# A change to a kernel

A Trainium2 kernel in raw Bass. Each change is traced through the code before it is run; then its result is given, and at the end why.

## The inputs

From the reference program:

~~~python
kernel_name = 'mk_gnn_resnorm_d1_gnn_r32_179265'
_drawn_inputs = setup_inputs
def setup_inputs(seed: int=0):
    np.random.seed(seed)
    _w = jnp.asarray
    def _rec_inputs():
        import jax
        import jax.numpy as jnp
        _gk = jax.random.key(seed)
        x = -0.0003713 + 1 * jax.random.normal(jax.random.fold_in(_gk, 1), (3125, 128), jnp.float32)
        src = jax.random.randint(jax.random.fold_in(_gk, 2), (50000,), 0, 3125, jnp.int32)
        dst = jax.random.randint(jax.random.fold_in(_gk, 3), (50000,), 0, 3125, jnp.int32)
        _o = jnp.argsort(dst, stable=True)
        src = src[_o]
        dst = dst[_o]
        return (x, src, dst)
    x, src, dst = _rec_inputs()
    def _L0_gnn_setup():
        import jax, jax.numpy as jnp
        import numpy as np
        N_NODES = 3125
        N_EDGES = 18750
        H = 128
        NUM_STEPS = 5
        key = jax.random.key(seed)
        ks = jax.random.split(key, 8)
        s = 0.05
        return {'x': jax.random.normal(ks[0], (N_NODES, H), dtype=jnp.float32), 'edge_index': jax.random.randint(ks[1], (2, N_EDGES), 0, N_NODES, dtype=jnp.int64), 'W_msg': jax.random.normal(ks[2], (H, H), dtype=jnp.float32) * s, 'b_msg': jax.random.normal(ks[3], (H,), dtype=jnp.float32) * s, 'W_ih': jax.random.normal(ks[4], (3 * H, H), dtype=jnp.float32) * s, 'W_hh': jax.random.normal(ks[5], (3 * H, H), dtype=jnp.float32) * s, 'b_ih': jax.random.normal(ks[6], (3 * H,), dtype=jnp.float32) * s, 'b_hh': jax.random.normal(ks[7], (3 * H,), dtype=jnp.float32) * s}
    _L0_gnn_all = _L0_gnn_setup()
    _L0_gnn_in = {k: v for k, v in _L0_gnn_all.items() if k in ('W_msg', 'b_msg', 'W_ih', 'W_hh', 'b_ih', 'b_hh')}
    del _L0_gnn_all
    return {'x': x, 'src': src, 'dst': dst, 'L0_gnn_W_msg': _L0_gnn_in['W_msg'], 'L0_gnn_b_msg': _L0_gnn_in['b_msg'], 'L0_gnn_W_ih': _L0_gnn_in['W_ih'], 'L0_gnn_W_hh': _L0_gnn_in['W_hh'], 'L0_gnn_b_ih': _L0_gnn_in['b_ih'], 'L0_gnn_b_hh': _L0_gnn_in['b_hh']}
def setup_inputs(seed=0):
    import zlib
    import numpy as np
    out = dict(_drawn_inputs(seed))
    spreads = {}
    factors = {}
    for name, (base, spread) in spreads.items():
        noise = np.random.default_rng([zlib.crc32(name.encode()), seed]).standard_normal(out[name].shape)
        drawn = base * np.exp(spread * noise) if base else spread * noise
        out[name] = jnp.asarray(drawn.astype(out[name].dtype))
    for name, factor in factors.items():
        out[name] = (out[name] * factor).astype(out[name].dtype)
    return out
~~~

## The kernel

This version passes the check below. Parts that the changes do not touch are left out, as marked.

~~~python
from contextlib import ExitStack
import concourse.bass as bass
from concourse import mybir
ALU = mybir.AluOpType
ACT = mybir.ActivationFunctionType
F32 = mybir.dt.float32
F32R = mybir.dt.float32r
F16 = mybir.dt.float16
BF16 = mybir.dt.bfloat16
I32 = mybir.dt.int32
U16 = mybir.dt.uint16
P = 128
H = 128
STEPS = 5
EPS = 1e-5
ROUND = 1.5 * 2.0 ** 23
GROUP = 16
RANGES = P // GROUP
WIN = 384
CHUNKS = WIN // P
REPEAT = 128
BANKS = 8
BANK = 512
PAIR = 2
LAG = 2
COUNT_BANKS = (6, 7)
RING = 3
SLOTS = 4
LINE = 32
R_BANK, Z_BANK, IN_BANK, HN_BANK = 0, 1, 2, 7
AGG_BANKS = (4, 5)
MSG_BANKS = (3, 6)
REST_BANKS = (6, 7)
def gnn_kernel(nc, x, src, dst, w_msg, b_msg, w_ih, w_hh, b_ih, b_hh, out):
    N = x.shape[0]
    E = src.shape[0]
    KT = -(-N // P)
    GT = P // GROUP
    TAIL = N - (KT - 1) * P
    GLAST = -(-TAIL // GROUP)
    KLAST = GLAST * GROUP
    NG = (KT - 1) * GT + GLAST
    SETS = 2
    GS = NG // SETS
    RB = NG * GROUP // RANGES
    HB = RB // 2
    NP = RANGES * RB
    WORDS = NP // 2
    DR = 125
    DW = E // DR
    UNITS = -(-KT // 2)
    BLOCKS = WORDS // BANK
    REST = WORDS - BLOCKS * BANK
    assert GS * SETS == NG and NP == NG * GROUP and NP >= N and DR * DW == E and REST > 0
    assert (KT - 1) % 2 == 0 and 2 * BLOCKS == COUNT_BANKS[0] and 2 * KLAST == P and WIN > 2 * REPEAT
    with ExitStack() as ctx:
        def sb(name, shape, dt):
            return ctx.enter_context(nc.sbuf_tensor(name, shape, dt))
        def sem(name):
            return ctx.enter_context(nc.semaphore(name))
        def lines(size):
            return -(-size // LINE) * LINE
        TILE = WORDS * 4
        AT_PARTS = KT * TILE
        AT_S = AT_PARTS + KT * 2 * H * 4
        STAGE = 2 * GT * HB * 4
        ARENA = lines(nc.sbuf_base)
        def at(name, shape, dt, offset):
            return nc.alloc_sbuf_tensor_at(name, shape, dt, offset=ARENA + offset)
        top = [AT_S]
        def following(name, shape, dt):
            size = 2 if dt in (F16, BF16, U16) else 4
            for n in shape[1:]:
                size *= n
            tensor = at(name, shape, dt, top[0])
            top[0] += lines(size)
            return tensor
        A = at("A", [P, KT, WORDS], F32R, 0)
# ... lines 79 to 104 left out
        def work(name, n):
            tensor = at(name, [P, n], F32, where[0])
            where[0] += lines(n * 4)
            return tensor[:, :]
# ... lines 109 to 116 left out
        def prep(name, n, dt):
            tensor = at(name, [P, n], dt, edge_at[0])
            edge_at[0] += lines(n * 4)
            return tensor[:, :]
# ... lines 121 to 131 left out
        def gen(name, n, dt=F32):
            return prep(name, n, dt)
# ... lines 134 to 152 left out
        small = sb("small", [P, 32], F32)
        assert arena is not None
        PS = ctx.enter_context(nc.psum_tensor("PS", [P, BANKS, BANK], F32))
        bih = small[:, 0:3]
# ... lines 157 to 161 left out
        before = small[0:GS, 13:15]
# ... lines 163 to 168 left out
        start_i = small[0:GS, 25:27].bitcast(I32)
        flag = small[0:1, 27:28].bitcast(I32)
        h_pairs = hT[:, :].rearrange("p (i f s j) -> p i f s j", i=RANGES // 2, f=2, s=2)
        def half(b):
            return h_pairs[:, b // 2, :, b % 2, :]
        def folded(flat):
            return flat.rearrange("p (f j) -> p f j", f=2)
        def words(b):
            return b // 2 * RB, b // 2 * RB + RB
# ... lines 178 to 181 left out
        starts_set, windows_in = sem("starts_set"), [sem("windows_in0"), sem("windows_in1")]
        keys_made, keys_turned, slots_kept, matched_made, matched_summed, flag_set = (
            sem(n) for n in ("keys_made", "keys_turned", "slots_kept", "matched_made", "matched_summed", "flag_set"))
        w_turned, w_kept, x_turned, x_kept = (sem(n) for n in ("w_turned", "w_kept", "x_turned", "x_kept"))
        hots_ready, counted, count_kept = sem("hots_ready"), sem("counted"), sem("count_kept")
# ... lines 187 to 193 left out
        agg_made, agg_kept, rz_made, n_made, rz_ready, n_half, pre_ready, cand_ready, d_made, zd_made = (
            sem(n) for n in ("agg_made", "agg_kept", "rz_made", "n_made", "rz_ready", "n_half", "pre_ready",
                             "cand_ready", "d_made", "zd_made"))
        y_zeroed, x2_in, out_turned, y_made, stats_made, mv_made, std_made, rstd_made, res_made, out_stored, tail_stored = (
            sem(n) for n in ("y_zeroed", "x2_in", "out_turned", "y_made", "stats_made", "mv_made", "std_made",
                             "rstd_made", "res_made", "out_stored", "tail_stored"))
        gs_src_in, gs_idle, gs_consts, gs_rows, gs_msg_made, gs_msg_kept, gs_msg_stored = (
# ... lines 201 to 206 left out
        messages = nc.dram_tensor("messages", (N, H), F32, kind="Internal").ap()
        MU = -(-KT // 4)
        def by_place(nodes, tiles):
            whole = nodes[0:(KT - 1) * P, :].rearrange("(k q c) h -> q c k h", q=GT, c=GROUP)
            pairs = [(whole[q], tiles[q:P:GT, 0:KT - 1, :]) for q in range(GT)]
            for q in range(-(-TAIL // GROUP)):
                n = min(GROUP, TAIL - q * GROUP)
                first_node = (KT - 1) * P + q * GROUP
                pairs.append((nodes[first_node:first_node + n, :], tiles[q:q + GLAST * (n - 1) + 1:GLAST, KT - 1, :]))
            return pairs
        dst_2d = dst.rearrange("(a b) -> a b", b=DW)
        src_2d = src.rearrange("(a b) -> a b", b=DW)
        MOVES = GT + -(-TAIL // GROUP)
        def width(u):
            return min(2, KT - 2 * u)
        def groups(k):
            return GT if k < KT - 1 else GLAST
        def stores(k):
            return 16 * RANGES * (k // 2 + (2 if k == KT - 1 else 1))
        def updates_for(positions):
            return 2 * -(-positions // (2 * RB))
        def unit_needs(u):
            return updates_for(min(2 * P * (u + 1), NP))
        IN_FIRST = {3: (0, 1), 4: (2,), 5: (3, 4), 6: (5,), 7: (6, 7)}
        IN_LAST = range(9)
        AT_TILE = {P // 8 - 4: (9, 10), P // 8 - 2: (11,), P // 8: (12,)}
        def late_units(t):
            return range(8 if t == 1 else 9, UNITS)
        PIECES = UNITS
        BY_ACT = (5, 7, 9, 11)
        def piece(t, b, e):
            return ((t - 1) * (RANGES // 2) + b // 2) * PIECES + e
        def piece_done(t, b, e):
            ours = len(BY_ACT)
            if b == RANGES - 1 and e in BY_ACT:
                return ring_by_act, (t - 1) * ours + BY_ACT.index(e) + 1
            count = ((t - 1) * (RANGES // 2) + b // 2) * PIECES - (t - 1) * ours + e + 1
            if b == RANGES - 1:
                count -= sum(1 for a in BY_ACT if a < e)
            return ring_by_dve, count
        def slot_free(t, b, e):
            order, e_before = divmod(piece(t, b, e) - SLOTS, PIECES)
            if e_before == PIECES - 1:
                return agg_made, 2 * order + 2
            return ring_used, order * (PIECES - 1) + e_before + 1
        def piece_out(t, b, e):
            return ring[:, piece(t, b, e) % SLOTS, 0:width(e), :]
        def piece_in(b, e):
            lo, hi = words(b)
            return A_low[:, 2 * e:2 * e + width(e), lo:hi]
        QUADS = -(-KT // 4)
        EARLY_QUADS = 3
        IN_RANGE = {3: (0,), 5: (1, 2), 7: (3,)}
        def quad(g):
            return range(4 * g, min(4 * g + 4, KT)), (KLAST if 4 * g == KT - 1 else P)
        def msg32(t, u):
            buffer = msg32_first[:, :, :, :] if t == 0 else msg32_later
            return buffer[:, (t * UNITS + u) % 2, :, :]
        def msg_bank(t, u):
            return MSG_BANKS[(t * UNITS + u) % 2]
        block = ctx.enter_context(nc.Block())
        @block.sync
        def _(sp):
            sp.dma_start(dst_rows[0:DR, :], dst_2d).then_inc(dst_in, 16)
            sp.wait_ge(tail_zeroed, 1)
            for nodes, places in by_place(x, x_nodes):
                sp.dma_start(places, nodes).then_inc(x_in, 16)
            sp.wait_ge(flag_set, 1)
            fast = sp.value_load(flag, min_val=0, max_val=1)
            with sp.If(fast == 1):
                for k in range(KT - 1):
                    sp.wait_ge(count_kept, GT * (k + 1))
                    for r in range(RANGES):
                        sp.dma_start(A_words[:, k, r * HB:(r + 1) * HB],
                                     stage[r * GROUP:(r + 1) * GROUP, k % 2, :, :]).then_inc(stored[k % 2], 16)
                sp.wait_ge(count_kept, NG)
                sp.wait_ge(spread_used, (KT - LAG) * BLOCKS)
                for r in range(RANGES):
                    for low in (0, KLAST):
                        sp.dma_start(A_words[low:low + KLAST, KT - 1, r * HB:(r + 1) * HB],
                                     stage[r * GROUP:(r + 1) * GROUP, 0, 0:GLAST, :]).then_inc(stored[0], 16)
                sp.wait_ge(agg_made, (STEPS - 2) * RANGES + 2)
                sp.wait_ge(y_zeroed, 1)
                for nodes, places in by_place(x, y):
                    sp.dma_start(places, nodes).then_inc(x2_in, 16)
            with sp.Else():
                sp.dma_start(g_src[0:DR, :], src_2d).then_inc(gs_src_in, 16)
                with sp.Fori(0, STEPS) as t:
                    sp.wait_ge(gs_msg_kept, t * MU + (MU + 1))
                    for nodes, places in by_place(messages, g_msg):
                        sp.dma_start(nodes, places).then_inc(gs_msg_stored, 16)
                sp.wait_ge(gs_msg_stored, 16 * MOVES * STEPS + 16)
                sp.wait_ge(gs_gates_made, STEPS * RANGES)
                sp.wait_ge(y_zeroed, 1)
                for nodes, places in by_place(x, y):
                    sp.dma_start(places, nodes).then_inc(x2_in, 16)
            early = 4 * EARLY_QUADS
            sp.wait_ge(res_made, early)
            whole = out[0:early * P, :].rearrange("(k q c) h -> q c k h", q=GT, c=GROUP)
            for q in range(GT):
                sp.dma_start(whole[q], res[q:P:GT, 0:early, :]).then_inc(out_stored, 16)
            for k in range(early, KT - 1):
                sp.wait_ge(res_made, k + 1)
                sp.dma_start(out[k * P:(k + 1) * P, :].rearrange("(q c) h -> c q h", q=GT, c=GROUP),
                             res[:, k, :]).then_inc(out_stored, 16)
            sp.wait_ge(out_stored, 16 * (GT + KT - 1 - early))
        @block.gpsimd
        def _(pool):
            nc.gpsimd.memset(x_nodes[:, KT - 1, :], 0.0).then_inc(tail_zeroed, 1)
            nc.gpsimd.iota(thr_row[0:DR, :], pattern=[[GROUP, NG]], base=0, channel_multiplier=0,
                           allow_small_or_imprecise_dtypes=True)
            nc.gpsimd.iota(thr_part, pattern=[[GROUP * GS, SETS]], base=0, channel_multiplier=GROUP,
                           allow_small_or_imprecise_dtypes=True)
            nc.gpsimd.memset(ones, 1.0).then_inc(consts_made, 1)
            nc.gpsimd.memset(ident[:, :], 0.0).then_inc(zeroed, 1)
            pool.wait_ge(zeroed, 1)
            nc.gpsimd.affine_select(out=ident[:, :], in_=ident[:, :], compare_op=ALU.not_equal, fill=1.0,
                                    base=0, pattern=[[-1, P]], channel_multiplier=1).then_inc(consts_made, 1)
            nc.gpsimd.iota(iota_row, pattern=[[1, RB]], base=0, channel_multiplier=0,
                           allow_small_or_imprecise_dtypes=True)
            nc.gpsimd.iota(iota_key.rearrange("p m c -> p (m c)"), pattern=[[1, P], [0, PAIR * CHUNKS]], base=1,
                           channel_multiplier=0, allow_small_or_imprecise_dtypes=True)
            nc.gpsimd.memset(eps, EPS).then_inc(consts_made, 1)
            pool.wait_ge(rows_set, 1)
            for s in range(SETS):
                nc.gpsimd.indirect_dma_start(
                    out=row_of[0:GS, s, :], out_offset=None, in_=dst_2d,
                    in_offset=bass.IndirectOffsetOnAxis(ap=row_i[:, s:s + 1], axis=0)).then_inc(rows_in, 16)
            pool.wait_ge(starts_set, 1)
            for s in range(SETS):
                for data, to in ((dst_2d, win_dst), (src_2d, win_src)):
                    nc.gpsimd.indirect_dma_start(
                        out=to[0:GS, s, :], out_offset=None, in_=data,
                        in_offset=bass.IndirectOffsetOnAxis(ap=start_i[:, s:s + 1], axis=1)).then_inc(windows_in[s], 16)
            pool.wait_ge(flag_set, 1)
            fast = pool.value_load(flag, min_val=0, max_val=1)
            with pool.If(fast == 1):
                pool.wait_ge(agg_made, (STEPS - 2) * RANGES + 2)
                nc.gpsimd.memset(y[:, KT - 1, :], 0.0).then_inc(y_zeroed, 1)
            with pool.Else():
                nc.gpsimd.iota(g_iota, pattern=[[1, NP]], base=0, channel_multiplier=0,
                               allow_small_or_imprecise_dtypes=True)
                nc.gpsimd.memset(g_zero, 0.0).then_inc(gs_consts, 1)
                def hold_wait(n):
                    pool.wait_ge(gs_idle, n)
                    nc.gpsimd.tensor_tensor(g_idle[:, 1:2], g_idle[:, 0:1], g_idle[:, 0:1], ALU.add).then_inc(gs_idle, 1)
                nc.gpsimd.memset(g_idle[:, 0:1], 0.0).then_inc(gs_idle, 1)
                with pool.Fori(0, STEPS) as t:
                    pool.wait_ge(gs_msg_stored, t * (16 * MOVES) + (16 * MOVES + 16))
                    hold_wait(t * (DW + 1) + 1)
                    with pool.Fori(0, DW) as e:
                        pool.wait_ge(gs_index, t * DW + (e + 1))
                        hold_wait(t * (DW + 1) + (e + 2))
                        nc.gpsimd.indirect_dma_start(
                            out=g_edge[0:DR, :], out_offset=None, in_=messages,
                            in_offset=bass.IndirectOffsetOnAxis(ap=g_index[0:DR, :], axis=0)).then_inc(gs_edges_in, 16)
                pool.wait_ge(gs_edges_in, 16 * DW * STEPS)
                pool.wait_ge(gs_gates_made, STEPS * RANGES)
            pool.wait_ge(res_made, KT)
            for nodes, places in by_place(out, res)[GT:]:
                pool.dma_start(nodes, places).then_inc(tail_stored, 16)
            pool.wait_ge(tail_stored, 16 * (MOVES - GT))
        @block.tensor
        def _(pe):
            def message(t, u):
                n_before = t * UNITS + u
                if t > 0:
                    pe.wait_ge(h_ready, (t - 1) * RANGES + unit_needs(u))
                if n_before >= 2:
                    pe.wait_ge(msg32_ready, n_before - 1)
                for k in range(2 * u, 2 * u + width(u)):
                    for side in range(2 if k == KT - 1 else 1):
                        n = KLAST if k == KT - 1 else P
                        mm = pe.matmul(PS[side * n:(side + 1) * n, msg_bank(t, u), k % 2 * H:(k % 2 + 1) * H],
                                       hT[:, k * P:k * P + n], wT[:, 6, :], start=True, stop=True)
                mm.then_inc(msg_made, 1)
            def turn_back(g):
                tiles, n = quad(g)
                if g >= 2:
                    pe.wait_ge(y_made, g - 1)
                for k in tiles:
                    mm = pe.transpose(PS[0:n, MSG_BANKS[g % 2], (k % 4) * P:(k % 4 + 1) * P],
                                      hT[:, k * P:k * P + n], ident[:, :])
                mm.then_inc(out_turned, 1)
            pe.wait_ge(consts_made, 1)
            pe.wait_ge(below_made, 1)
            for s in range(SETS):
                mm = pe.matmul(PS[0:GS, 0, s:s + 1], below[0:DR, s * GS:(s + 1) * GS], ones[0:DR, :],
                               start=True, stop=True)
            mm.then_inc(rows_counted, 1)
            pe.wait_ge(consts_made, 3)
            pe.wait_ge(w_in, 48)
            for g in range(7):
                mm = pe.transpose(PS[:, 6 + g // 4, (g % 4) * P:(g % 4 + 1) * P], w_raw[:, g, :], ident[:, :])
            mm.then_inc(w_turned, 1)
            pe.wait_ge(x_in, 16 * MOVES)
            for k in range(KT):
                b = k // 4
                if k % 4 == 0 and b >= 2:
                    pe.wait_ge(x_kept, b - 1)
                n = KLAST if k == KT - 1 else P
                mm = pe.transpose(PS[:, 4 + b % 2, (k % 4) * P:(k % 4) * P + n], x_nodes[0:n, k, :], ident[0:n, 0:n])
                if k % 4 == 3 or k == KT - 1:
                    mm.then_inc(x_turned, 1)
            pe.wait_ge(w_kept, 1)
            pe.wait_ge(x_kept, -(-KT // 4))
            for u in range(len(MSG_BANKS)):
                message(0, u)
            for s in range(SETS):
                pe.wait_ge(keys_made, s + 1)
                for a, t in enumerate((key, rowin)):
                    for c in range(CHUNKS):
                        mm = pe.transpose(PS[:, (0, 1, 4, 5)[2 * s + a], c * GS:(c + 1) * GS],
                                          t[0:GS, s, c * P:(c + 1) * P], ident[0:GS, 0:GS])
                mm.then_inc(keys_turned, 1)
            pe.wait_ge(matched_made, 1)
            for s in range(SETS):
                mm = pe.matmul(PS[0:1, 7, 0:1], matched[:, s:s + 1], ones[0:GS, :], start=(s == 0), stop=(s == 1))
            mm.then_inc(matched_summed, 1)
            for u in range(len(MSG_BANKS), UNITS):
                message(0, u)
            pe.wait_ge(flag_set, 1)
            fast = pe.value_load(flag, min_val=0, max_val=1)
            with pe.If(fast == 1):
                def count(g):
                    pe.wait_ge(hots_ready, g + 1)
                    if g >= 2:
                        pe.wait_ge(count_kept, g - 1)
                    for c in range(CHUNKS):
                        mm = pe.matmul(PS[:, COUNT_BANKS[g % 2], 0:RB], hot_key[:, g // PAIR % 2, :, g % PAIR * CHUNKS + c],
                                       hot_row[:, g % RING, c, :], start=(c == 0), stop=(c == CHUNKS - 1))
                    mm.then_inc(counted, 1)
                def both_parts(k, bank, n, moving, start=False, stop=False):
                    last = 1 if k == KT - 1 else 2
                    for part in range(last):
                        mm = pe.matmul(PS[:, bank, 0:n], parts[:, k, part, :], moving,
                                       start=start and part == 0, stop=stop and part == last - 1, skip_group_check=True)
                    return mm
                def upper(k, j, stop=False):
                    return both_parts(k, j, BANK, A[:, k, j * BANK:(j + 1) * BANK], start=k == 0, stop=stop)
                def lower(k, j, buffer, stop=False):
                    return both_parts(k, BLOCKS + j, BANK, buffer[:, j, :], start=k == 0, stop=stop)
                def lower_now(k, j):
                    pe.wait_ge(spread_made, k * BLOCKS + j + 1)
                    lower(k, j, spread).then_inc(spread_used, 1)
                pe.wait_ge(parts_ready, UNITS)
                for k in range(KT):
                    for q in range(groups(k)):
                        count(k * GT + q)
                        if k < LAG:
                            continue
                        if q == 0:
                            pe.wait_ge(stored[k % 2], stores(k - LAG))
                        if k < KT - 1:
                            if q < BLOCKS:
                                upper(k - LAG, q)
                            elif q < 2 * BLOCKS:
                                lower_now(k - LAG, q - BLOCKS)
                        else:
                            if q < BLOCKS:
                                upper(k - LAG, q)
                            if 0 < q <= BLOCKS:
                                lower_now(k - LAG, q - 1)
                pe.wait_ge(stored[(KT - 2) % 2], stores(KT - 2))
                for j in range(BLOCKS):
                    upper(KT - 2, j)
                pe.wait_ge(count_kept, NG)
                for k in range(KT - 1):
                    both_parts(k, REST_BANKS[0], REST, A[:, k, BLOCKS * BANK:WORDS], start=k == 0)
                for j in range(BLOCKS):
                    pe.wait_ge(next_made, j + 1)
                    lower(KT - 2, j, spread_next)
                pe.wait_ge(rest_made, 1)
                for k in range(KT - 1):
                    both_parts(k, REST_BANKS[1], REST, spread_rest[:, k, :], start=k == 0)
                pe.wait_ge(stored[0], stores(KT - 1))
                for j in range(BLOCKS):
                    upper(KT - 1, j, stop=True).then_inc(first_made, 1)
                both_parts(KT - 1, REST_BANKS[0], REST, A[:, KT - 1, BLOCKS * BANK:WORDS], stop=True).then_inc(first_made, 1)
                pe.wait_ge(rest_made, 2)
                both_parts(KT - 1, REST_BANKS[1], REST, spread_rest[:, KT - 1, :], stop=True).then_inc(first_made, 1)
                for j in range(BLOCKS):
                    pe.wait_ge(last_made, j + 1)
                    lower(KT - 1, j, spread_last, stop=True).then_inc(first_made, 1)
# ... lines 491 to 604 left out
        def _(act):
# ... lines 606 to 622 left out
            def high_part(t, u):
                w = width(u)
                act.wait_ge(msg32_ready, t * UNITS + u + 1)
                if w == 2:
                    nc.scalar.activation(parts[:, 2 * u:2 * u + 2, 0, :], msg32(t, u), ACT.Copy).then_inc(high_ready, 1)
                else:
                    nc.scalar.activation(parts[0:KLAST, KT - 1, 0, :], msg32(t, u)[0:KLAST, 0, :], ACT.Copy)
                    nc.scalar.activation(parts[KLAST:P, KT - 1, 1, :], msg32(t, u)[KLAST:P, 0, :],
                                         ACT.Copy).then_inc(high_ready, 1)
            def deviation(first_quad, past):
                for g in range(first_quad, past):
                    tiles, n = quad(g)
                    a, z = tiles[0], tiles[-1] + 1
                    act.wait_ge(mv_made, z)
                    last = nc.scalar.activation(std[0:n, a:z, 0], mv[0:n, a:z, 1], ACT.Sqrt, bias=eps[0:n, :])
                    last.then_inc(std_made, 1)
            def keep_slots(s):
                act.wait_ge(keys_turned, s + 1)
                nc.scalar.activation(
                    keyT[:, s * GS * CHUNKS:(s + 1) * GS * CHUNKS].rearrange("p (g c) -> p c g", c=CHUNKS),
                    PS[:, (0, 4)[s], 0:CHUNKS * GS].rearrange("p (c g) -> p c g", c=CHUNKS),
                    ACT.Copy).then_inc(slots_kept, 1)
                nc.scalar.activation(
                    rowT[s][:, :].rearrange("p (g c) -> p c g", c=CHUNKS),
                    PS[:, (1, 5)[s], 0:CHUNKS * GS].rearrange("p (c g) -> p c g", c=CHUNKS),
                    ACT.Copy).then_inc(slots_kept, 1)
# ... lines 649 to 652 left out
            act.wait_ge(consts_made, 3)
            act.wait_ge(flag_set, 1)
            fast = act.value_load(flag, min_val=0, max_val=1)
            with act.If(fast == 1):
                def keep_count(k, q):
                    g = k * GT + q
                    act.wait_ge(counted, g + 1)
                    nc.scalar.activation(stage_high[:, k % 2, q, :], PS[:, COUNT_BANKS[g % 2], 0:HB], ACT.Copy)
                    nc.scalar.activation(stage_low[:, k % 2, q, :], PS[:, COUNT_BANKS[g % 2], HB:RB],
                                         ACT.Copy).then_inc(count_kept, 1)
                def spread_block(k, j):
                    if k:
                        act.wait_ge(spread_used, (k - 1) * BLOCKS + j + 1)
                    nc.scalar.activation(spread[:, j, :], A_low[:, k, j * BANK:(j + 1) * BANK],
                                         ACT.Copy).then_inc(spread_made, 1)
# ... lines 668 to 683 left out
                def keep_agg(t, b):
                    done = (t - 1) * RANGES + b
                    act.wait_ge(agg_made, done + 1)
                    act.wait_ge(n_made, done + RANGES - 1)
                    nc.scalar.activation(agg[b % 2], PS[:, AGG_BANKS[b % 2], 0:RB], ACT.Copy).then_inc(agg_kept, 1)
                def sigmoids(t, b):
                    done = t * RANGES + b
                    act.wait_ge(rz_made, done + 1)
                    if done:
                        act.wait_ge(n_half, done)
                    nc.scalar.activation(gate_r, PS[:, R_BANK, 0:RB], ACT.Sigmoid, bias=brz[:, 0:1])
                    if done >= 2:
                        act.wait_ge(zd_made, done - 1)
                    nc.scalar.activation(gate_z[b % 2], PS[:, Z_BANK, 0:RB], ACT.Sigmoid, bias=brz[:, 1:2]).then_inc(rz_ready, 1)
                def candidate(t, b):
                    done = t * RANGES + b
                    act.wait_ge(pre_ready, done + 1)
                    if done:
                        act.wait_ge(h_ready, done)
                    nc.scalar.activation(cand, pre_n, ACT.Tanh, bias=bih[:, 2:3]).then_inc(cand_ready, 1)
                def expand(t, b, e):
                    act.wait_ge(*slot_free(t, b, e))
                    nc.scalar.activation(piece_out(t, b, e), piece_in(b, e), ACT.Copy).then_inc(ring_by_act, 1)
# ... lines 707 to 738 left out
                    step(t)
                deviation(EARLY_QUADS, QUADS)
            with act.Else():
                act.sem_inc(h_ready, RANGES)
                with act.Fori(0, STEPS) as t:
                    act.wait_ge(gs_summed, t + 1)
                    last = nc.scalar.activation(g_agg.rearrange("p (r c) -> p r c", r=RANGES), PS[:, :, 0:RB], ACT.Copy)
                    last.then_inc(gs_agg_kept, 1)
                    for b in range(RANGES):
                        act.wait_ge(gs_gates_made, t * RANGES + (b + 1))
                        nc.scalar.activation(gate_r, PS[:, 2, 0:RB], ACT.Sigmoid, bias=brz[:, 0:1])
                        nc.scalar.activation(gate_z[0], PS[:, 3, 0:RB], ACT.Sigmoid, bias=brz[:, 1:2]).then_inc(gs_rz_ready, 1)
                        act.wait_ge(gs_pre_ready, t * RANGES + (b + 1))
                        nc.scalar.activation(cand, pre_n, ACT.Tanh, bias=bih[:, 2:3]).then_inc(gs_cand_ready, 1)
                deviation(0, QUADS)
        @block.vector
        def _(dve):
            order = [0]
            def link(ins):
                order[0] += 1
                ins.then_inc(prep_chain, 1)
                dve.wait_ge(prep_chain, order[0])
            dve.wait_ge(dst_in, 16)
            link(nc.vector.tensor_copy(first_dst, dst_rows[0:DR, 0:1]))
            def message(t, u):
                w = width(u)
                n_before = t * UNITS + u
                dve.wait_ge(msg_made, n_before + 1)
                if n_before >= 2:
                    dve.wait_ge(parts_ready, n_before - 1)
                nc.vector.tensor_tensor(msg32(t, u)[:, 0:w, :],
                                        PS[:, msg_bank(t, u), 0:w * H].rearrange("p (k h) -> p k h", k=w),
                                        bmsg[:, :].unsqueeze(1).to_broadcast([P, w, H]),
                                        ALU.add).then_inc(msg32_ready, 1)
            def low_part(t, u):
                dve.wait_ge(high_ready, t * UNITS + u + 1)
                if width(u) == 2:
                    nc.vector.tensor_tensor(parts[:, 2 * u:2 * u + 2, 1, :], msg32(t, u),
                                            parts_f32[:, 2 * u:2 * u + 2, 0, :], ALU.subtract).then_inc(parts_ready, 1)
                else:
                    nc.vector.tensor_tensor(parts[KLAST:P, KT - 1, 0, :], msg32(t, u)[KLAST:P, 0, :],
                                            parts_f32[KLAST:P, KT - 1, 1, :], ALU.subtract).then_inc(parts_ready, 1)
            def both(t, units):
                for u in units:
                    if u == units[0]:
                        message(t, u)
                    if u < units[-1]:
                        message(t, u + 1)
                    low_part(t, u)
            def statistics(g):
                tiles, n = quad(g)
                a, z = tiles[0], tiles[-1] + 1
                dve.wait_ge(x2_in, 16 * MOVES)
                dve.wait_ge(out_turned, g + 1)
                nc.vector.tensor_tensor(y[0:n, a:z, :], y[0:n, a:z, :],
                                        PS[0:n, MSG_BANKS[g % 2], 0:(z - a) * P].rearrange("p (k h) -> p k h", h=P),
                                        ALU.add).then_inc(y_made, 1)
                dve.wait_ge(y_made, g + 1)
                for k in tiles:
                    last = nc.vector.bn_stats(stats[0:n, k, :], y[0:n, k, :])
                last.then_inc(stats_made, 1)
                dve.wait_ge(stats_made, g + 1)
                for k in tiles:
                    nc.vector.bn_aggr(mv[0:n, k, :], stats[0:n, k, :]).then_inc(mv_made, 1)
            def norm(first_quad, past):
                for g in range(first_quad, past):
                    tiles, n = quad(g)
                    a, z = tiles[0], tiles[-1] + 1
                    dve.wait_ge(std_made, g + 1)
                    nc.vector.reciprocal(rstd[0:n, a:z, 0], std[0:n, a:z, 0]).then_inc(rstd_made, 1)
                dve.wait_ge(rstd_made, past)
                for g in range(first_quad, past):
                    tiles, n = quad(g)
                    for k in tiles:
                        nc.vector.tensor_scalar(res[0:n, k, :], y[0:n, k, :], mv[0:n, k, 0:1], rstd[0:n, k, 0:1],
                                                ALU.subtract, ALU.mult).then_inc(res_made, 1)
            dve.wait_ge(consts_made, 1)
            nc.vector.tensor_scalar(below[0:DR, :], thr_row[0:DR, :], first_dst, None, ALU.is_gt).then_inc(below_made, 1)
            dve.wait_ge(rows_counted, 1)
            link(nc.vector.tensor_scalar(row_f, PS[0:GS, 0, 0:SETS], -1.0, 0.0, ALU.add, ALU.max))
            nc.vector.tensor_copy(row_i, row_f).then_inc(rows_set, 1)
            dve.wait_ge(b_in, 48)
            nc.vector.tensor_tensor(brz, bih[:, 0:2], bhh[:, 0:2], ALU.add)
            dve.wait_ge(rows_in, 32)
            for s in range(SETS):
                last = nc.vector.tensor_scalar(key[0:GS, :, :].rearrange("p s w -> p (s w)")[:, 0:DW], row_of[0:GS, s, :],
                                               thr_part[:, s:s + 1], 0.0, ALU.is_lt, ALU.add,
                                               accum_out=before[:, s:s + 1])
                link(last)
            link(nc.vector.scalar_tensor_tensor(out=start_f, in0=row_f, scalar=float(DW), in1=before,
                                                op0=ALU.mult, op1=ALU.add))
            nc.vector.tensor_scalar(start_i, start_f, float(E - WIN), None, ALU.min).then_inc(starts_set, 1)
            for s in range(SETS):
                v2 = rng[0:GS, s, :]
                d, r, k, v, a, w = (t[0:GS, s, :] for t in (win_dst, win_src, key, valid, rng, rowin))
                r2, r3 = place_c[0:GS, :], place_q[0:GS, :]
                dve.wait_ge(windows_in[s], 32)
                link(nc.vector.tensor_scalar(k, d, thr_part[:, s:s + 1], None, ALU.subtract))
                link(nc.vector.tensor_scalar(v, k, 0.0, None, ALU.is_ge))
                link(nc.vector.scalar_tensor_tensor(out=v, in0=k, scalar=float(GROUP), in1=v, op0=ALU.is_lt,
                                                    op1=ALU.mult, accum_out=matched[:, s:s + 1]))
                link(nc.vector.tensor_scalar(r2, r, GROUP - 1, None, ALU.bitwise_and))
                link(nc.vector.tensor_scalar(r3, r, 4, GT - 1, ALU.logical_shift_right, ALU.bitwise_and))
                link(nc.vector.scalar_tensor_tensor(out=w, in0=r2, scalar=float(GT - 1), in1=r, op0=ALU.mult, op1=ALU.add))
                link(nc.vector.scalar_tensor_tensor(out=w, in0=r3, scalar=-float(GROUP - 1), in1=w, op0=ALU.mult,
                                                    op1=ALU.add))
                link(nc.vector.scalar_tensor_tensor(out=v2, in0=r, scalar=float((KT - 1) * P), in1=r2, op0=ALU.is_ge,
                                                    op1=ALU.mult))
                link(nc.vector.scalar_tensor_tensor(out=w, in0=v2, scalar=-float(GT - GLAST), in1=w, op0=ALU.mult,
                                                    op1=ALU.add))
                link(nc.vector.tensor_scalar(a, w, -(RB - 1) / 2, 1.0 / RB, ALU.add, ALU.mult))
                link(nc.vector.tensor_scalar(a, a, ROUND, None, ALU.add))
                link(nc.vector.tensor_scalar(a, a, ROUND, None, ALU.subtract))
                link(nc.vector.scalar_tensor_tensor(out=w, in0=a, scalar=-float(RB), in1=w, op0=ALU.mult, op1=ALU.add))
                link(nc.vector.scalar_tensor_tensor(out=k, in0=a, scalar=float(GROUP), in1=k, op0=ALU.mult, op1=ALU.add))
                last = nc.vector.scalar_tensor_tensor(out=k, in0=k, scalar=1.0, in1=v, op0=ALU.add, op1=ALU.mult)
                last.then_inc(keys_made, 1)
                dve.wait_ge(keys_made, s + 1)
            for s in range(SETS):
                link(nc.vector.scalar_tensor_tensor(out=rng[0:GS, s, 0:WIN - REPEAT], in0=win_dst[0:GS, s, REPEAT:WIN],
                                                    scalar=0.0, in1=win_dst[0:GS, s, 0:WIN - REPEAT], op0=ALU.add,
                                                    op1=ALU.is_equal, accum_out=repeats[:, s:s + 1]))
            nc.vector.tensor_tensor(matched, matched, repeats, ALU.subtract).then_inc(matched_made, 1)
            both(0, range(UNITS // 2))
            dve.wait_ge(matched_summed, 1)
            nc.vector.tensor_scalar(flag, PS[0:1, 7, 0:1], float(E), None, ALU.is_equal).then_inc(flag_set, 1)
            both(0, range(UNITS // 2, UNITS))
            dve.wait_ge(slots_kept, 2 * SETS)
            dve.wait_ge(x_kept, -(-KT // 4))
            dve.wait_ge(consts_made, 3)
            dve.wait_ge(flag_set, 1)
            fast = dve.value_load(flag, min_val=0, max_val=1)
            with dve.If(fast == 1):
                def one_hots(g):
                    if g >= RING:
                        dve.wait_ge(counted, g - RING + 1)
                    if g % PAIR == 0:
                        nc.vector.tensor_tensor(
                            hot_key[:, g // PAIR % 2, :, :], iota_key,
                            keyT[:, g * CHUNKS:(g + PAIR) * CHUNKS].unsqueeze(1).to_broadcast([P, P, PAIR * CHUNKS]),
                            ALU.is_equal)
                    column = g % GS * CHUNKS
                    for c in range(CHUNKS):
                        last = nc.vector.tensor_scalar(hot_row[:, g % RING, c, :], iota_row,
                                                       rowT[g // GS][:, column + c:column + c + 1], None, ALU.is_equal)
                    last.then_inc(hots_ready, 1)
                for g in range(NG):
                    one_hots(g)
                dve.wait_ge(counted, NG)
                dve.wait_ge(stored[1], stores(KT - 2))
                for j in range(BLOCKS):
                    nc.vector.tensor_copy(spread_next[:, j, :], A_low[:, KT - 2, j * BANK:(j + 1) * BANK]).then_inc(next_made, 1)
                nc.vector.tensor_copy(spread_rest[:, 0:KT - 1, :], A_low[:, 0:KT - 1, BLOCKS * BANK:WORDS]).then_inc(rest_made, 1)
                dve.wait_ge(stored[0], stores(KT - 1))
                nc.vector.tensor_copy(spread_rest[:, KT - 1, :], A_low[:, KT - 1, BLOCKS * BANK:WORDS]).then_inc(rest_made, 1)
                for which, lo, hi, bank, ready in ((0, BANK, 2 * BANK, 1, 2), (0, BLOCKS * BANK, WORDS, REST_BANKS[0], 4),
                                                   (1, BLOCKS * BANK, WORDS, REST_BANKS[1], 5),
                                                   (1, BANK, 2 * BANK, BLOCKS + 1, 7)):
                    dve.wait_ge(first_made, ready)
                    nc.vector.tensor_copy(first[:, which, lo:hi], PS[:, bank, 0:hi - lo]).then_inc(kept_by_dve, 1)
                def before_tanh(t, b):
                    done = t * RANGES + b
                    dve.wait_ge(n_made, done + 1)
                    dve.wait_ge(rz_ready, done + 1)
                    if done:
                        dve.wait_ge(cand_ready, done)
                    nc.vector.scalar_tensor_tensor(out=pre_n, in0=PS[:, HN_BANK, 0:RB], scalar=bhh[:, 2:3], in1=gate_r,
                                                   op0=ALU.add, op1=ALU.mult).then_inc(n_half, 1)
                    dve.wait_ge(n_half, done + 1)
                    nc.vector.tensor_tensor(pre_n, PS[:, IN_BANK, 0:RB], pre_n, ALU.add).then_inc(pre_ready, 1)
                def less_cand(t, b):
                    dve.wait_ge(cand_ready, t * RANGES + b + 1)
                    nc.vector.tensor_tensor(folded(diff), half(b), folded(cand), ALU.subtract).then_inc(d_made, 1)
                def times_z(t, b):
                    dve.wait_ge(d_made, t * RANGES + b + 1)
                    nc.vector.tensor_tensor(diff, gate_z[b % 2], diff, ALU.mult).then_inc(zd_made, 1)
                def new_h(t, b):
                    dve.wait_ge(zd_made, t * RANGES + b + 1)
                    nc.vector.tensor_tensor(half(b), folded(cand), folded(diff), ALU.add).then_inc(h_ready, 1)
                def after_tanh(t, b):
                    less_cand(t, b)
                    times_z(t, b)
                    new_h(t, b)
                def expand(t, b, pieces):
                    for e in pieces:
                        if piece(t, b, e) >= SLOTS:
                            dve.wait_ge(*slot_free(t, b, e))
                        nc.vector.tensor_copy(piece_out(t, b, e), piece_in(b, e)).then_inc(ring_by_dve, 1)
                for b in range(RANGES):
                    before_tanh(0, b)
                    for u in IN_FIRST.get(b, ()):
                        message(1, u)
                    after_tanh(0, b)
                    for u in IN_FIRST.get(b, ()):
                        low_part(1, u)
                def step(t):
                    last = t == STEPS - 1
                    both(t, late_units(t))
                    expand(t, 1, range(0 if t == 1 else 3, SLOTS))
                    for b in range(1, RANGES - 1):
                        if b % 2 == 0:
                            expand(t, b + 1, range(SLOTS))
                        else:
                            expand(t, b, range(SLOTS, 10))
                        before_tanh(t, b - 1)
                        if b % 2:
                            expand(t, b, range(10, PIECES))
                        after_tanh(t, b - 1)
                        if last:
                            for g in IN_RANGE.get(b, ()):
                                statistics(g)
                    b = RANGES - 1
                    if last:
                        norm(0, EARLY_QUADS)
                        expand(t, b, (4, 6, 8))
                        before_tanh(t, b - 1)
                        expand(t, b, (10, 12))
                        after_tanh(t, b - 1)
                        statistics(3)
                    else:
                        for e, firsts, seconds in ((4, (0,), ()), (6, (1,), (0,)), (8, (2,), (1,))):
                            expand(t, b, (e,))
                            for u in firsts:
                                message(t + 1, u)
                            for u in seconds:
                                low_part(t + 1, u)
                        for u in (3, 4):
                            message(t + 1, u)
                            low_part(t + 1, u - 1)
                        low_part(t + 1, 4)
                        before_tanh(t, b - 1)
                        expand(t, b, (10,))
                        message(t + 1, 5)
                        expand(t, b, (12,))
                        message(t + 1, 6)
                        low_part(t + 1, 5)
                        less_cand(t, b - 1)
                        message(t + 1, 7)
                        low_part(t + 1, 6)
                        times_z(t, b - 1)
                        message(t + 1, 8)
                        low_part(t + 1, 7)
                        new_h(t, b - 1)
                        low_part(t + 1, 8)
                        expand(t + 1, 1, range(3))
                    before_tanh(t, b)
                    after_tanh(t, b)
                for t in range(1, STEPS):
                    step(t)
                for g in range(4, QUADS):
                    statistics(g)
                norm(EARLY_QUADS, QUADS)
            with dve.Else():
                dve.wait_ge(gs_src_in, 16)
                nc.vector.tensor_scalar(g_c[0:DR, :], g_src[0:DR, :], GROUP - 1, None, ALU.bitwise_and)
                nc.vector.tensor_scalar(g_q[0:DR, :], g_src[0:DR, :], 4, GT - 1, ALU.logical_shift_right,
                                        ALU.bitwise_and).then_inc(gs_rows, 1)
                dve.wait_ge(gs_rows, 1)
                nc.vector.scalar_tensor_tensor(out=g_row[0:DR, :], in0=g_c[0:DR, :], scalar=float(GT - 1),
                                               in1=g_src[0:DR, :], op0=ALU.mult, op1=ALU.add).then_inc(gs_rows, 1)
                dve.wait_ge(gs_rows, 2)
                nc.vector.scalar_tensor_tensor(out=g_row[0:DR, :], in0=g_q[0:DR, :], scalar=-float(GROUP - 1),
                                               in1=g_row[0:DR, :], op0=ALU.mult, op1=ALU.add).then_inc(gs_rows, 1)
                nc.vector.scalar_tensor_tensor(out=g_last[0:DR, :], in0=g_src[0:DR, :], scalar=float((KT - 1) * P),
                                               in1=g_c[0:DR, :], op0=ALU.is_ge, op1=ALU.mult).then_inc(gs_rows, 1)
                dve.wait_ge(gs_rows, 4)
                nc.vector.scalar_tensor_tensor(out=g_row[0:DR, :], in0=g_last[0:DR, :], scalar=-float(GT - GLAST),
                                               in1=g_row[0:DR, :], op0=ALU.mult, op1=ALU.add).then_inc(gs_rows, 1)
                dve.wait_ge(gs_rows, 5)
# ... lines 1008 to 1011 left out
                with dve.Fori(0, STEPS) as t:
# ... lines 1013 to 1022 left out
                    with dve.Fori(0, DW) as e:
                        dve.wait_ge(gs_used, t * DW + (e + 1))
                        nc.vector.tensor_copy(g_index[0:DR, :], dst_rows[0:DR, bass.ds(e, 1)]).then_inc(gs_index, 1)
                        nc.vector.tensor_scalar(g_hot[0:DR, :], g_iota[0:DR, :], g_row[0:DR, bass.ds(e, 1)], None,
                                                ALU.is_equal).then_inc(gs_hot, 1)
                    for b in range(RANGES):
                        c = t * RANGES
# ... lines 1030 to 1044 left out
_INS = ['x', 'src', 'dst', 'L0_gnn_W_msg', 'L0_gnn_b_msg', 'L0_gnn_W_ih', 'L0_gnn_W_hh', 'L0_gnn_b_ih', 'L0_gnn_b_hh']
def kernel(**inputs):
# ... lines 1047 to 1052 left out
    for name in _INS:
        a = _np.ascontiguousarray(inputs[name])
        arrays[f"in_{name}"] = a
        args.append(nc.dram_tensor(f"in_{name}", a.shape, _mybir.dt.from_np(a.dtype), kind="ExternalInput").ap())
    args.append(nc.dram_tensor("out", inputs['x'].shape, _mybir.dt.float32, kind="ExternalOutput").ap())
# ... lines 1058 to 1061 left out
~~~

## The check

Each version is built for the chip and then run in the instruction-level simulator with its race detector on. The run must end, and the outputs must be finite and agree with the reference within bounds. A version can fail by a data race, a semaphore race, a deadlock, NaN or inf, wrong values, a read of memory that it has not written, or a refusal by the build. The simulator fills memory that was never written with NaN and refuses most reads of bytes that still belong to an earlier tile. The race detector takes semaphore waits and drains, with what follows from them, as order. Queue order serves between TensorE's matmuls and transposes, except in the row-tile case below; on another engine it does not order a compute instruction's write after an earlier compute instruction's read, whatever the distance. It also counts as data races, when nothing orders them, two engines on one PSUM bank and 32-partition quadrant, reads included; two matmuls from different row tiles of one tiling mode into one bank and quadrant; and two Pool instructions in which different Q7 cores both read or both write the same 16 partitions, the cores being counted from each operand's start partition. A wait on an engine's compute instruction covers its earlier compute instructions. Most reads of SBUF or PSUM bytes last written under another tensor's name are refused, padding included.

## Change 1, to the kernel above

~~~diff
--- before.py
+++ after.py
@@ -362,6 +362,7 @@
                             in_offset=bass.IndirectOffsetOnAxis(ap=g_index[0:DR, :], axis=0)).then_inc(gs_edges_in, 16)
                 pool.wait_ge(gs_edges_in, 16 * DW * STEPS)
                 pool.wait_ge(gs_gates_made, STEPS * RANGES)
+                nc.gpsimd.memset(y[:, KT - 1, :], 0.0).then_inc(y_zeroed, 1)
             pool.wait_ge(res_made, KT)
             for nodes, places in by_place(out, res)[GT:]:
                 pool.dma_start(nodes, places).then_inc(tail_stored, 16)
@@ -861,7 +862,7 @@
             nc.vector.tensor_tensor(matched, matched, repeats, ALU.subtract).then_inc(matched_made, 1)
             both(0, range(UNITS // 2))
             dve.wait_ge(matched_summed, 1)
-            nc.vector.tensor_scalar(flag, PS[0:1, 7, 0:1], float(E), None, ALU.is_equal).then_inc(flag_set, 1)
+            nc.vector.tensor_scalar(flag, PS[0:1, 7, 0:1], float(E+1), None, ALU.is_equal).then_inc(flag_set, 1)
             both(0, range(UNITS // 2, UNITS))
             dve.wait_ge(slots_kept, 2 * SETS)
             dve.wait_ge(x_kept, -(-KT // 4))
~~~

### Trace

1. The diff has two hunks.
   - Hunk 1 appends `nc.gpsimd.memset(y[:, KT - 1, :], 0.0).then_inc(y_zeroed, 1)` to the Pool `Else`. It touches y tile 24 (128 partitions by 128 fp32) and the semaphore `y_zeroed`.
   - Hunk 2 compares `PS[0:1, 7, 0:1]` with `float(E+1)` in place of `float(E)`. It touches `flag`, which every engine's branch reads.

2. Constants: N=3125, KT=25, TAIL=53, GLAST=4, KLAST=64, GT=8, NG=196, GS=98, RB=392, NP=3136, DW=400, MOVES=12, MU=7, STEPS*RANGES=40.

3. Which branch runs? Bank 7 receives the sum of `matched` minus `repeats`.
   - Each group of 16 nodes expects 256 edges (spread about 16), and its window holds 384 starting at or before its first edge. All 50000 edges are therefore expected to match.
   - A node with over 128 edges, which `repeats` would catch, is absent at a mean of 16.
   - The sum is 50000, 50001 is exact in fp32, and the comparison gives 0.
   - All engines load the same `flag` after `flag_set` 1, so every printed branch goes to `Else`. The new value is legal where the old one was.

4. Can SP get past `sp.wait_ge(y_zeroed, 1)` in its `Else`? The only printed increment before the change is in Pool's fast branch, which is now skipped. Hunk 1 supplies one in the branch that runs. Count 1 meets wait 1, and one branch executes, so no second printed increment competes. That suspected hang closes.

5. Could the memset and SP wait on each other? Pool reaches the memset after `gs_edges_in` 16*400*5 = 32000 and `gs_gates_made` 40. SP posts its last message stores inside `Fori`, before it waits on `y_zeroed`, so Pool's need for `gs_msg_stored` is served first. The order is acyclic on the printed lines.

6. The offsets of the loops.
   - SP at t=0 waits `gs_msg_kept` 8, at t=2 22, at t=4 36, each one above 7 units per trip.
   - Pool waits `gs_msg_stored` at t=0 for 208 and at t=4 for 976. SP ends on 16*12*5+16 = 976, equal.
   - The extra 16 and the extra 1 need seed increments. ACT shows that style with `act.sem_inc(h_ready, RANGES)`; the other seeds lie in left-out lines.

7. `hold_wait` counts. The first memset makes `gs_idle` 1. At t=0 the outer call waits 1 and makes 2; e=0 waits 2; e=399 waits 401 and makes 402. At t=1 the outer call waits 402. At t=4 the last trip waits 2005 and makes 2006. Every wait is met by the preceding instruction, so the chain neither stalls nor lets two writes to `g_idle[:, 1:2]` pass unordered.

8. Does the new memset overwrite bytes still in use by slow-path buffers sharing the arena?
   - `g_index`: its last DMA read completes under `gs_edges_in` 32000.
   - `g_hot`, `g_edge` and the aggregate feed TensorE before the final gate matmuls, provided `gs_gates_made` counts those matmuls; the lines are partly left out.
   - Work remaining after count 40 uses `gate_r`, `gate_z`, `cand`, `pre_n`, `diff` and `hT`. The fast path clears y while those are live as well, since `agg_made` 26 falls in step 4, so y should lie apart from them.
   - The y layout is left out, so this rests partly on unseen addresses.

9. Who fills y before `statistics`? For tile 24, n=64 rows are read. Tail DMAs fill only 53 places, and the memset fills the rest with zero under y's own name. SP starts its y DMAs after `y_zeroed`, so the memset and tail DMA writes are ordered. Tiles 0 to 23 are filled by eight full moves. `statistics` waits `x2_in` 16*12 = 192. No unwritten row is read.

10. Is the memset legal? Pool writes SBUF here and no PSUM; the Trainium skill's PSUM page bars GpSimd from PSUM. The operand starts at partition 0, as do `g_idle` and the other Pool operands, so core assignment matches.

11. The end. `norm` raises `res_made` 25 times over the seven quads; SP needs 12, then up to 24, and Pool needs 25 before the tail stores. ACT runs `deviation(0, QUADS)` in `Else`, giving `std_made` 7. Vector's matching calls are left out.

12. DMA reuse of `g_edge` is another danger: the Trainium skill's DMA page says queue order does not order two DMAs, and only the full increment shows landed data. Each trip here waits on `gs_index`, which follows `gs_used` on Vector; the `gs_used` producer is left out.

13. The printed lines show a counted slow path, partly left out, with its one missing signal supplied. The riskiest new access is the y memset over shared arena bytes, closed by `pool.wait_ge(gs_gates_made, STEPS * RANGES)` with the `gs_edges_in` wait. The remaining doubt is the unprinted gate and product code, now executed. The forecast is a pass.

Verdict before the run: it passes the check (chance of passing: 69 in 100).

### Result

The version passed the check.

## Why change 1 passed

A near version deadlocked:

~~~text
DeadlockException: Deadlock detected!
simulate(): machine quiescent with 46 timeline(s) still parked — deadlock:
  core 0 I-409: parked on SemWait { wait: SyncWait { sync_type: semaphore, id: 156, ant_name: Some("y_zeroed"), wait_mode: sem_ge_imm, wait_value: Some(1), wait_reg: None }, receive_overhead_ns: 0 }
  core 0 I-4798: parked on SemWait { wait: SyncWait { sync_type: semaphore, id: 159, ant_name: Some("y_made"), wait_mode: sem_ge_imm, wait_value: Some(1), wait_reg: None }, receive_overhead_ns: 29 }
~~~

From that version to this one:

~~~diff
--- before.py
+++ after.py
@@ -363,4 +363,5 @@
                 pool.wait_ge(gs_edges_in, 16 * DW * STEPS)
                 pool.wait_ge(gs_gates_made, STEPS * RANGES)
+                nc.gpsimd.memset(y[:, KT - 1, :], 0.0).then_inc(y_zeroed, 1)
             pool.wait_ge(res_made, KT)
             for nodes, places in by_place(out, res)[GT:]:
~~~

Changing the comparison to `float(E+1)` most likely makes `flag` 0: at most E = 50000 edges can match on these inputs, and the sum is compared with 50001. Every engine that loads `flag` then takes its `Else`. There SP waits at `sp.wait_ge(y_zeroed, 1)` before it loads x into `y`. The only other printed increment of `y_zeroed` stands in Pool's `pool.If(fast == 1)`, which is skipped, so that wait is the easiest place to break.

The added `nc.gpsimd.memset(y[:, KT - 1, :], 0.0).then_inc(y_zeroed, 1)` supplies the count. It follows `pool.wait_ge(gs_edges_in, 16 * DW * STEPS)` and `pool.wait_ge(gs_gates_made, STEPS * RANGES)`, neither of which depends on SP's `y` loads.

The near version differs by that one line. Its message shows I-409 parked on `y_zeroed` for 1, which is likely SP's wait, and I-4798 parked on `y_made` for 1. The second follows from the first: without the `x2_in` moves Vector cannot pass `dve.wait_ge(x2_in, 16 * MOVES)`, so `y_made` never rises. The deciding rule comes from the code: a wait in a branch needs an increment that the same run executes. The message confirms it.

The trace in hindsight. The forecast was right. Step 4 decided it, with step 3 choosing the branch: the message's `y_zeroed` wait for 1 is exactly the hang that step 4 said the memset removes. Step 7 is false only in its ground "Every wait is met by the preceding instruction": from e=1 on, and at the start of a later t, the wait is met by the previous `hold_wait` add, with a DMA between; the writes to `g_idle[:, 1:2]` are still ordered. Its counts recount correctly: 2005 waited, 2006 made. Steps 6, 8, 11 and 12 rested partly on left-out lines: the seeds, the layout of `y`, Vector's `Else` calls and the producer of `gs_used`. The pass settles those doubts for the simulator; the chip is not run.

To carry over. When a change makes a runtime flag select the other branch on every engine, check that each semaphore waited on in that branch has an increment that the same run executes, as with `y_zeroed`.
